# A change to a kernel

A Trainium2 kernel in raw Bass. Each change is traced through the code before it is run; then its result is given, and at the end why.

## The inputs

From the reference program:

~~~python
kernel_name = 'mk_vit_tower_d2_tok_img256_r4_a0c09e'
~~~

The reference program's inputs, by name, type and shape:

~~~text
x: float32 [8, 3, 128, 128]
L0_tok_Wp: float32 [768, 64]
L0_tok_bp: float32 [64]
L0_tok_W1: float32 [2, 64]
L0_tok_b1: float32 [64]
L0_tok_W2: float32 [64, 64]
L0_tok_b2: float32 [64]
L0_attn_Wq: float32 [512, 64]
L0_attn_Wk: float32 [64, 64]
L0_attn_Wv: float32 [64, 64]
L0_attn_Wo: float32 [64, 512]
L0_ffn_attention_mask: float32 [8, 1, 1, 1024]
L0_ffn_wr: float32 [64, 1]
L0_ffn_br: float32 [1]
L0_ffn_w1: float32 [64, 256]
L0_ffn_b1: float32 [256]
L0_ffn_w2: float32 [256, 64]
L0_ffn_b2: float32 [64]
L1_attn_edge_index: int32 [2, 16384]
L1_attn_edge_attr: float32 [16384, 3]
L1_attn_Wq: float32 [64, 64]
L1_attn_bq: float32 [64]
L1_attn_Wk: float32 [64, 64]
L1_attn_bk: float32 [64]
L1_attn_Wv: float32 [64, 64]
L1_attn_bv: float32 [64]
L1_attn_Wo: float32 [64, 64]
L1_attn_bo: float32 [64]
L1_attn_We: float32 [3, 8]
L1_attn_be: float32 [8]
L1_ffn_router_w: float32 [8, 64]
L1_ffn_w1: float32 [8, 64, 64]
L1_ffn_b1: float32 [8, 64]
L1_ffn_w2: float32 [8, 64, 64]
L1_ffn_b2: float32 [8, 64]
~~~

## The kernel

This version passes the check below. Parts that the changes do not touch are left out, as marked.

~~~python
import numpy as np
import concourse.bass as bass
from concourse import mybir
from contextlib import ExitStack
P = 128
BATCH, CH, SIDE, PATCH = 8, 3, 128, 16
NP = SIDE // PATCH
TOK = NP * NP
D = 64
HEADS = 8
HD = D // HEADS
EXPERTS = 8
HID = 4 * D
KX = CH * PATCH * PATCH // P
SC0 = 1.0 / float(np.sqrt(np.float32(8)))
SC0_INV = float(np.nextafter(np.float32(1) / np.float32(SC0), np.float32(4)))
FIELDS = {
    "first": [("Wp", P, KX * D), ("posW2", D + 2, D), ("posW1", 3, D), ("grid", 3, P)],
    "attn0": [("ident", P, P), ("Wq0", P, 4 * D), ("Wk0", P, D), ("WvT", D, 2 * D), ("WoT", P, 4 * D),
              ("col_idx", P, 1), ("row_pow", P, 2)],
    "mid": [("w1f", D, HID), ("w2f", P, HID // P * D), ("b2f", 1, D), ("ones_row", 1, P), ("wr", D, 1), ("br", P, 1),
            ("b1f", P, HID // P), ("eye2", P, TOK), ("earlier", P, TOK), ("Wq1", D, 2 * P), ("Wk1", D, 2 * P),
            ("Wv1", D, D), ("Wo1", D, D), ("bv_rep", P, D), ("bo_rep", P, D), ("We", 4, HEADS),
            ("bq1", P, 2), ("bk1", P, 2)],
    "moe": [("rwT", D, EXPERTS), ("w1e", D, EXPERTS * D), ("w2e", P, EXPERTS // 2 * D), ("b2e", EXPERTS, D),
            ("b1e", P, EXPERTS // 2), ("earlier8", P, EXPERTS * EXPERTS), ("sel3", 3 * EXPERTS, EXPERTS * D)],
}
def width(group):
    return sum(n for _, _, n in FIELDS[group])
def vit_tower(nc, I, packs, out):
# ... lines 31 to 34 left out
    ALU = mybir.AluOpType
    ACT = mybir.ActivationFunctionType
    X = mybir.AxisListType.X
    NT = BATCH * TOK
    SLOTS = NT // P
    HALF = NT // 2
    EDGES = I["L1_attn_edge_index"].shape[1]
    ROWE = EDGES // P
    KSEL = max(1, TOK // 2) - 1
    EPS = 1e-5
    WARM = 12
    EXPO = 127
    ABSENT = D * EXPO
    ctx = ExitStack()
    with ctx:
        def sb(name, shape, dt=fp32):
            return ctx.enter_context(nc.sbuf_tensor(name, shape, dt))
        def sem(name):
            return ctx.enter_context(nc.semaphore(name))
        pack = {g: sb(f"pack_{g}", [P, width(g)]) for g in FIELDS}
        at = {}
# ... lines 56 to 66 left out
        w1f, b2f, ones_row, wr, br, b1f = at["w1f"], at["b2f"], at["ones_row"], at["wr"], at["br"], at["b1f"]
        w2f = at["w2f"].rearrange("p (k d) -> p k d", d=D)
        eye2, earlier = at["eye2"], at["earlier"]
        WqP = at["Wq1"].rearrange("d (g n) -> d g n", g=2)
        WkP = at["Wk1"].rearrange("d (g n) -> d g n", g=2)
        Wv1, Wo1, bv_rep, bo_rep, WeB, bq1, bk1 = (at[n] for n in ("Wv1", "Wo1", "bv_rep", "bo_rep", "We", "bq1", "bk1"))
        rwT, b2e, b1e = at["rwT"], at["b2e"], at["b1e"]
        w1e = at["w1e"].rearrange("d (e f) -> d e f", f=D)
        w2e = at["w2e"].rearrange("p (q d) -> p q d", d=D)
        earlier8 = at["earlier8"].rearrange("p (e f) -> p e f", e=EXPERTS)
        Xt = sb("Xt", [P, 2, KX, HALF])
        warm = sb("warm", [P, 512], bf16)
        neg_half = sb("neg_half", [P, SLOTS])
# ... lines 80 to 84 left out
        G = sb("G", [D, HEADS, D])
# ... lines 86 to 104 left out
        xT = [sb(f"xT{i}", [P, NT]) for i in range(4)]
        res = [sb(f"res{i}", [P, SLOTS, D]) for i in range(4)]
# ... lines 107 to 116 left out
        tie = sb("tie", [P, SLOTS, TOK])
        ahead = sb("ahead", [P, SLOTS, TOK])
        rank = sb("rank", [P, SLOTS])
        gate = sb("gate", [P, SLOTS])
        qT1 = sb("qT1", [P, 2, NT])
        kT1 = sb("kT1", [P, 2, NT])
        vB = sb("vB", [P, BATCH, 4, 2 * (HD + 1)])
        top1 = sb("top1", [P, SLOTS, HEADS])
        E1 = sb("E1", [P, SLOTS, HEADS, TOK])
        ET = sb("ET", [P, SLOTS, 4, P])
        rden = sb("rden", [P, SLOTS, HEADS])
        ctxn = sb("ctxn", [P, SLOTS, D])
        ctxT = sb("ctxT", [D, NT])
        lg = sb("lg", [P, SLOTS, EXPERTS])
        lgd = sb("lgd", [P, SLOTS, EXPERTS])
        lgt = sb("lgt", [P, SLOTS, EXPERTS])
# ... lines 133 to 143 left out
        psum = ctx.enter_context(nc.psum_tensor("psum", [P, 8, 512], fp32))
        B = [psum[:, i, :] for i in range(8)]
# ... lines 146 to 148 left out
        s_warm, const_half, const_edge, const_l1, const_moe = (sem(n) for n in
                                                               ("warm_ready", "const_half", "const_edge", "const_l1", "const_moe"))
# ... lines 151 to 156 left out
        s_st, s_mv, s_var, s_rstd = sem("stats_done"), sem("meanvar_done"), sem("var_ready"), sem("rstd_ready")
        s_xn, s_xt, s_xt_ev, s_res = sem("xn_ready"), sem("xT_ps"), sem("xT_ready"), sem("res_ready")
        s_q0, s_q0_ev, s_v0, s_v0_ev = sem("q0_ps"), sem("q0_ready"), sem("v0_ps"), sem("v0_ready")
        s_sc0, s_mx0, s_sub0, s_exp0 = sem("scores0_ps"), sem("max0_done"), sem("shifted0"), sem("exp0_done")
        s_sum0, s_rinv, s_wos, s_wosd = sem("sum0_done"), sem("rinv_ready"), sem("wos_ready"), sem("wos3_ready")
        s_m0, s_m0_ev, s_o0 = sem("mix0_ps"), sem("mix0_ready"), sem("attn0_ps")
        s_wr, s_hid, s_gelu, s_y = sem("weights_ps"), sem("hid_ps"), sem("gelu_ready"), sem("ffn_ps")
        s_vec = sem("vector_step")
        s_q1, s_q1_ev, s_k1, s_k1_ev = sem("q1_ps"), sem("q1_ready"), sem("k1_ps"), sem("k1_ready")
        s_v1, s_v1_ev, s_h2b = sem("v1_ps"), sem("v1_ready"), sem("h2_bias_ready")
        s_sc1, s_mx1, s_sub1, s_exp1 = sem("scores1_ps"), sem("max1_done"), sem("shifted1"), sem("exp1_done")
        s_et, s_et_ev_a, s_et_ev_v, s_av = sem("ET_ps"), sem("ET_ready_act"), sem("ET_ready_dve"), sem("ctx_ps")
        s_ctx, s_ctxT, s_ctxT_ev, s_o1 = sem("ctx_ready"), sem("ctxT_ps"), sem("ctxT_ready"), sem("attn1_ps")
        s_lg, s_lgd, s_lgt, s_comb = sem("logits_ps"), sem("logit_gap"), sem("logit_tanh"), sem("comb_ready")
        s_eh, s_eg, s_cr, s_gs = sem("expert_hid_ps"), sem("expert_gelu"), sem("comb_rep_ps"), sem("expert_scaled")
        s_ct, s_ct_ev, s_fin, s_out_v, s_out_a = sem("combT_ps"), sem("combT_ready"), sem("moe_ps"), sem("out_dve"), sem("out_act")
        s_c3, s_c3_ev = sem("comb3T_ps"), sem("comb3T_ready")
        C3 = B[3][0:3 * EXPERTS, 0:NT // 2].bitcast(bf16)
        block = ctx.enter_context(nc.Block())
        def bc(ap, axis, n):
            u = ap.unsqueeze(axis)
            shape = list(u.shape)
            shape[axis] = n
            return u.broadcast_to(shape)
        @block.sync
        def _(sp):
            def load(dst, src, s):
                sp.dma_start(dst, src).then_inc(s, 16)
# ... lines 185 to 197 left out
        def _(pool):
            gp = nc.gpsimd
            gp.iota(iota16[:, :, :], [[1, 16], [0, P]], base=0, channel_multiplier=0,
                    allow_small_or_imprecise_dtypes=True).then_inc(const_edge, 1)
            gp.memset(neg_half[:, :], -0.5).then_inc(const_half, 1)
            pool.wait_ge(in_attn0, 16)
            gp.tensor_copy(row_pow[:, :], row_pow_f).then_inc(const_edge, 1)
            gp.tensor_copy(ident_h[:, :], ident).then_inc(const_moe, 1)
            gp.memset(biasP[:, :, :], 0.0).then_inc(const_l1, 1)
            gp.memset(attr[:, :], 1.0).then_inc(const_l1, 1)
            gp.memset(vB[:, :, :, :], 0.0).then_inc(const_l1, 1)
            pool.wait_ge(const_l1, 3)
            for u in range(2):
                gp.memset(vB[u * TOK:(u + 1) * TOK, :, :, u * (HD + 1) + HD:u * (HD + 1) + HD + 1], 1.0).then_inc(const_l1, 1)
                pool.wait_ge(const_l1, 4 + u)
            def power(k, c):
                n = 2 * k + c
                pool.wait_ge(s_var, n + 1)
                gp.tensor_tensor(rstd[:, k, 2 * c:2 * c + 2], var[:, k, 2 * c:2 * c + 2], neg_half[:, 0:2],
                                 ALU.pow).then_inc(s_rstd, 1)
            def residual(k, c):
                n = 2 * k + c
                pool.wait_ge(s_xn, n + 1)
                sl = slice(2 * c, 2 * c + 2)
                gp.tensor_tensor(res[k][:, sl, :], h[k][:, sl, :], xn[k][:, sl, 0, :], ALU.add).then_inc(s_res, 1)
            pool.wait_ge(const_half, 1)
            power(0, 0)
            power(0, 1)
            pool.wait_ge(s_edge, 1)
            gp.indirect_dma_start(out=attr[:, 0:3], out_offset=None, in_=I["L1_attn_edge_attr"],
                                  in_offset=bass.IndirectOffsetOnAxis(ap=edge_u[:, 0:1], axis=0)).then_inc(in_attr, 16)
            for s in range(SLOTS - 1):
                pool.wait_ge(s_rinv, s + 1)
                for u in range(2):
                    gp.tensor_tensor(WoS[:, s, 4 * u:4 * u + 4, :].rearrange("p (b n) d -> p b n d", b=2),
                                     bc(WoT[:, 2 * u:2 * u + 2, :], 1, 2),
                                     bc(top0[:, 2, s, 4 * u:4 * u + 4].rearrange("p (b n) -> p b n", b=2), 3, D),
                                     ALU.mult).then_inc(s_wos, 1)
            power(1, 0)
            power(1, 1)
            pool.wait_ge(in_moe, 16)
            gp.tensor_copy(sel3[:, :, :].rearrange("k q m -> k (q m)"), at["sel3"]).then_inc(const_moe, 1)
            residual(1, 0)
            residual(1, 1)
            power(2, 0)
            power(2, 1)
            for c in range(2):
                sl = slice(2 * c, 2 * c + 2)
                gp.tensor_tensor(res[2][:, sl, :], h[2][:, sl, :], bc(bo_rep, 1, 2), ALU.add).then_inc(s_h2b, 1)
            power(3, 0)
            power(3, 1)
# ... lines 249 to 251 left out
        def _(act):
            sc = nc.scalar
            act.dma_start(ids[:, :], I["L1_attn_edge_index"][1, :].rearrange("(p e) -> p e", p=P)).then_inc(in_ids, 16)
            for c in range(2):
                act.dma_start(Xt[:, c, KX // 2:KX, :], packs["x"][:, c, KX // 2:KX, :]).then_inc(in_x[c], 16)
            def layer_xT(k, c):
                n = 2 * k + c
                rows_ = P if k == 0 else D
                act.wait_ge(s_xt, n + 1)
                sc.activation(xT[k][0:rows_, c * HALF:(c + 1) * HALF], B[c][0:rows_, 0:HALF], ACT.Copy).then_inc(s_xt_ev, 1)
            act.wait_ge(s_posh, 1)
            sc.activation(posh[0:D, :], B[4][0:D, 0:P], ACT.Relu).then_inc(s_posh_ev, 1)
            for c in range(2):
                act.wait_ge(s_emb, c + 1)
                sc.activation(h[0][:, 2 * c:2 * c + 2, :].rearrange("p s d -> p (s d)"), B[2 + c][:, 0:P],
                              ACT.Copy).then_inc(s_h0, 1)
                if c == 0:
                    act.wait_ge(s_g, 1)
                    sc.activation(G[:, 0:HEADS:2, :], B[6][0:D, 0:256].rearrange("p (q c) -> p q c", c=D), ACT.Copy).then_inc(s_g_ev, 1)
                    sc.activation(G[:, 1:HEADS:2, :], B[5][0:D, 0:256].rearrange("p (q c) -> p q c", c=D), ACT.Copy).then_inc(s_g_ev, 1)
            for c in range(2):
                layer_xT(0, c)
                for u in range(2):
                    act.wait_ge(s_q0, 2 * c + u + 1)
                    bank = (B[4], B[5], B[6], B[2])[2 * c + u]
                    sc.activation(qT0[:, u, 4 * c:4 * c + 4, :, :].rearrange("p b q n -> p q b n"),
                                  bank[:, :].rearrange("p (q b n) -> p q b n", q=2, n=TOK), ACT.Copy).then_inc(s_q0_ev, 1)
            act.wait_ge(s_v0, 1)
            sc.activation(v0[:, :], B[3][:, :], ACT.Copy).then_inc(s_v0_ev, 1)
            for s in range(SLOTS):
                act.wait_ge(s_sub0, s + 1)
                sc.activation(E0[:, s, :, :], E0[:, s, :, :], ACT.Exp, scale=SC0).then_inc(s_exp0, 1)
            sc.preload_act_table(ACT.Gelu_apprx_tanh)
            act.wait_ge(in_mid, 16)
            sc.activation(bq_scaled[:, :], bq1, ACT.Copy, scale=SC0).then_inc(s_bq, 1)
            for c in range(2):
                act.wait_ge(s_m0, c + 1)
                bank = (B[6], B[2])[c]
                sc.activation(M0[:, 2 * c:2 * c + 2, :].rearrange("p s d -> p (s d)"), bank[:, 0:P], ACT.Copy).then_inc(s_m0_ev, 1)
            layer_xT(1, 0)
            layer_xT(1, 1)
            for c in range(2):
                act.wait_ge(s_hid, c + 1)
                for k in range(2):
                    sc.activation(hid[:, k, c * HALF:(c + 1) * HALF], B[4 + c][:, k * HALF:(k + 1) * HALF],
# ... lines 297 to 299 left out
            layer_xT(2, 1)
            act.wait_ge(s_bq, 1)
            for c in range(2):
                act.wait_ge(s_q1, c + 1)
                for g in range(2):
                    sc.activation(qT1[:, g, c * HALF:(c + 1) * HALF], B[4 + 2 * c][:, g * HALF:(g + 1) * HALF],
                                  ACT.Identity, bias=bq_scaled[:, g:g + 1], scale=SC0).then_inc(s_q1_ev, 1)
            def exp1(s):
                act.wait_ge(s_sub1, s + 1)
                sc.activation(E1[:, s, :, :], E1[:, s, :, :], ACT.Exp).then_inc(s_exp1, 1)
            def et_copy(s):
                act.wait_ge(s_et, s + 1)
                bank = B[(1, 2, 3, 6)[s]]
                sc.activation(ET[:, s, :, :].rearrange("p q n -> p (q n)"), bank[:, :], ACT.Copy).then_inc(s_et_ev_a, 1)
            exp1(0)
            exp1(1)
            et_copy(0)
            et_copy(1)
            exp1(2)
            exp1(3)
            et_copy(2)
            sc.preload_act_table(ACT.Gelu)
            for c in range(2):
                act.wait_ge(s_ctxT, c + 1)
                bank = (B[7], B[0])[c]
                sc.activation(ctxT[:, c * HALF:(c + 1) * HALF], bank[0:D, 0:HALF], ACT.Copy).then_inc(s_ctxT_ev, 1)
            layer_xT(3, 0)
            layer_xT(3, 1)
            act.wait_ge(in_moe, 16)
            for q in range(4):
                if q == 2:
                    act.wait_ge(s_lgd, 1)
                    sc.activation(lgt[:, :, :], lgd[:, :, :], ACT.Tanh).then_inc(s_lgt, 1)
                act.wait_ge(s_eh, q + 1)
                sc.activation(ge[:, q, :], B[4 + q][:, :], ACT.Gelu, bias=b1e[:, q:q + 1]).then_inc(s_eg, 1)
            act.wait_ge(s_ct, 1)
            sc.activation(combT[:, :], B[4][0:EXPERTS, :], ACT.Copy).then_inc(s_ct_ev, 1)
            act.wait_ge(s_fin, 1)
            act.wait_ge(s_out_v, 1)
            sc.activation(h[4][:, 2:4, :].rearrange("p s d -> p (s d)"), B[5][:, P:2 * P], ACT.Copy).then_inc(s_out_a, 1)
        @block.vector
        def _(dve):
            ve = nc.vector
            step = [0]
            def link(ins):
                step[0] += 1
                ins.then_inc(s_vec, 1)
                dve.wait_ge(s_vec, step[0])
# ... lines 348 to 360 left out
            def ln_stats(k, c):
                for s in (2 * c, 2 * c + 1):
                    ve.bn_stats(stats[:, k, s, :], h[k][:, s, :]).then_inc(s_st, 1)
                for s in (2 * c, 2 * c + 1):
                    dve.wait_ge(s_st, 4 * k + s + 1)
                    ve.bn_aggr(mv[:, k, s, :], stats[:, k, s, :]).then_inc(s_mv, 1)
                dve.wait_ge(s_mv, 4 * k + 2 * c + 2)
                ve.tensor_scalar(var[:, k, 2 * c:2 * c + 2], mv[:, k, 2 * c:2 * c + 2, 1], EPS, None,
                                 ALU.add).then_inc(s_var, 1)
            def ln_norm(k, c):
                dve.wait_ge(s_rstd, 2 * k + c + 1)
                for s in (2 * c, 2 * c + 1):
                    copies = 2 if k == 0 else 1
                    ins = ve.tensor_scalar(xn[k][:, s, 0:copies, :], bc(h[k][:, s, :], 1, copies), mv[:, k, s, 0:1],
                                           rstd[:, k, s:s + 1], ALU.subtract, ALU.mult)
                ins.then_inc(s_xn, 1)
# ... lines 377 to 386 left out
            link(ve.tensor_tensor(last[:, 2, :], last[:, 1, :], expo[:, :, 0], ALU.max))
            ve.tensor_scalar(last[:, 0, :], last[:, 2, :], float(D), col_idx, ALU.mult, ALU.add).then_inc(s_key, 1)
            def softmax0_shift(s):
                c, j = s // 2, s % 2
                S = psum[:, 4 * c:4 * c + 2, j * 256:(j + 1) * 256].rearrange("p u (q t) -> p u q t", t=TOK)
                top = top0[:, 0, s, :].rearrange("p (u q) -> p u q", u=2)
                dve.wait_ge(s_sc0, c + 1)
                ve.tensor_reduce(top, S, X, ALU.max).then_inc(s_mx0, 1)
                dve.wait_ge(s_mx0, s + 1)
                ve.tensor_tensor(E0[:, s, :, :].rearrange("p (u q) t -> p u q t", u=2), S, bc(top, 3, TOK),
                                 ALU.subtract).then_inc(s_sub0, 1)
            def softmax0_sum(s):
                dve.wait_ge(s_exp0, s + 1)
                ve.tensor_reduce(top0[:, 1, s, :], E0[:, s, :, :], X, ALU.add).then_inc(s_sum0, 1)
                dve.wait_ge(s_sum0, s + 1)
                ve.reciprocal(top0[:, 2, s, :], top0[:, 1, s, :]).then_inc(s_rinv, 1)
# ... lines 403 to 416 left out
            for u in range(2):
                ve.tensor_tensor(WoS[:, 3, 4 * u:4 * u + 4, :].rearrange("p (b n) d -> p b n d", b=2),
                                 bc(WoT[:, 2 * u:2 * u + 2, :], 1, 2),
                                 bc(top0[:, 2, 3, 4 * u:4 * u + 4].rearrange("p (b n) -> p b n", b=2), 3, D),
                                 ALU.mult).then_inc(s_wosd, 1)
            for c in range(2):
                dve.wait_ge(s_o0, c + 1)
                sl = slice(2 * c, 2 * c + 2)
                ve.tensor_tensor(h[1][:, sl, :], h[0][:, sl, :], (B[3], B[7])[c][:, 0:P].rearrange("p (s d) -> p s d", s=2),
                                 ALU.add).then_inc(s_h, 1)
                dve.wait_ge(s_h, c + 1)
                ln_stats(1, c)
# ... lines 429 to 446 left out
            dve.wait_ge(s_eb, 1)
            dve.wait_ge(const_l1, 1)
            ve.tensor_scalar(biasP[:, :, :].rearrange("j g (h k) -> j g h k", h=4)[:, :, :, HD:HD + 1].rearrange("j g h k -> j g (h k)"),
                             B[7][0:TOK, 448:456].rearrange("j (g h) -> j g h", g=2), edge[:, 1:2], None, ALU.mult).then_inc(s_biasP, 1)
            for c in range(2):
                dve.wait_ge(s_y, c + 1)
# ... lines 453 to 463 left out
            for g in range(2):
                ins = ve.tensor_scalar(kbias[:, g, :], B[7][:, 320 + g * TOK:320 + (g + 1) * TOK], bk1[:, g:g + 1],
                                       None, ALU.add)
            ins.then_inc(s_kb_ev, 1)
            dve.wait_ge(s_kb_ev, 1)
            for c in range(2):
                dve.wait_ge(s_k1, c + 1)
                for g in range(2):
                    ve.tensor_tensor(kT1[:, g, c * HALF:(c + 1) * HALF].rearrange("p (b n) -> p b n", n=TOK),
                                     B[5 + 2 * c][:, g * HALF:(g + 1) * HALF].rearrange("p (b n) -> p b n", n=TOK),
                                     bc(kbias[:, g, :], 1, 4), ALU.add).then_inc(s_k1_ev, 1)
            dve.wait_ge(const_l1, 5)
            def softmax1_shift(s):
                c, j = s // 2, s % 2
                S = psum[:, 4 * c:4 * c + 4, j * P:(j + 1) * P].rearrange("p q (g t) -> p q g t", t=TOK)
                top = top1[:, s, :].rearrange("p (q g) -> p q g", g=2)
                dve.wait_ge(s_sc1, c + 1)
                ve.tensor_reduce(top, S, X, ALU.max).then_inc(s_mx1, 1)
                dve.wait_ge(s_mx1, s + 1)
                ve.tensor_tensor(E1[:, s, :, :].rearrange("p (q g) t -> p q g t", g=2), S, bc(top, 3, TOK),
                                 ALU.subtract).then_inc(s_sub1, 1)
            for s in range(SLOTS):
                softmax1_shift(s)
            dve.wait_ge(s_v1, 1)
            for u in range(2):
                half = slice(u * TOK, (u + 1) * TOK)
                ins = ve.tensor_tensor(vB[half, :, :, u * (HD + 1):u * (HD + 1) + HD],
                                       B[0][half, :].rearrange("p (b q k) -> p b q k", b=BATCH, k=HD)[:, :, 4 * u:4 * u + 4, :],
                                       bc(bv_rep[half, :].rearrange("p (q k) -> p q k", k=HD)[:, 4 * u:4 * u + 4, :], 1, BATCH),
                                       ALU.add)
            ins.then_inc(s_v1_ev, 1)
            dve.wait_ge(s_et, 4)
            ve.tensor_copy(ET[:, 3, :, :].rearrange("p q n -> p (q n)"), B[6][:, :]).then_inc(s_et_ev_v, 1)
            for c in range(2):
                sl = slice(2 * c, 2 * c + 2)
                C = (B[4], B[5])[c][:, 0:2 * HEADS * (HD + 1)].rearrange("p (s q k) -> p s q k", s=2, k=HD + 1)
                dve.wait_ge(s_av, c + 1)
                link(ve.reciprocal(rden[:, sl, :], C[:, :, :, HD]))
                for g in range(2):
                    ins = ve.tensor_tensor(ctxn[:, sl, 32 * g:32 * g + 32].rearrange("p s (q k) -> p s q k", k=HD),
                                           C[:, :, g:HEADS:2, 0:HD], bc(rden[:, sl, g:HEADS:2], 3, HD), ALU.mult)
                ins.then_inc(s_ctx, 1)
            for c in range(2):
                sl = slice(2 * c, 2 * c + 2)
                dve.wait_ge(s_o1, c + 1)
                dve.wait_ge(s_h2b, c + 1)
                ve.tensor_tensor(h[3][:, sl, :], res[2][:, sl, :], (B[1], B[2])[c][:, 0:P].rearrange("p (s d) -> p s d", s=2),
                                 ALU.add).then_inc(s_h, 1)
                dve.wait_ge(s_h, 4 + c + 1)
                ln_stats(3, c)
            ln_norm(3, 0)
            ln_norm(3, 1)
            dve.wait_ge(s_lg, 1)
# ... lines 517 to 530 left out
            link(ve.tensor_scalar(esum[:, 1, :], esum[:, 0, :], 0.5, None, ALU.mult))
            ve.tensor_tensor(lgd[:, :, :], lg[:, :, :], bc(esum[:, 1, :], 2, EXPERTS), ALU.subtract).then_inc(s_lgd, 1)
            dve.wait_ge(s_lgt, 1)
            link(ve.tensor_scalar(sel, lgt[:, :, :].rearrange("p s e -> p (s e)"), 0.5, 0.5, ALU.mult, ALU.add))
            ve.scalar_tensor_tensor(comb[:, :, :].rearrange("p s e -> p (s e)"), erank[:, :], 2.0, sel,
                                    ALU.is_lt, ALU.mult).then_inc(s_comb, 1)
            dve.wait_ge(s_comb, 1)
            link(ve.tensor_copy(comb3[:, :, 0, :], comb[:, :, :]))
# ... lines 539 to 544 left out
            for q in range(4):
                dve.wait_ge(s_eg, q + 1)
                dve.wait_ge(s_cr, q + 1)
                ve.tensor_tensor(gs[:, q, :], ge[:, q, :], (B[2], B[1], B[0], B[3])[q][:, :], ALU.mult).then_inc(s_gs, 1)
            dve.wait_ge(s_fin, 1)
            ve.tensor_copy(h[4][:, 0:2, :].rearrange("p s d -> p (s d)"), B[5][:, 0:P]).then_inc(s_out_v, 1)
        @block.tensor
        def _(pe):
            mm = nc.tensor.matmul
            def tr(o, i, n):
                return nc.tensor.transpose(o, i, ident[0:n, 0:n])
            def keep_clock(bank, n):
                for _ in range(n):
                    mm(B[bank][:, :], lhsT=warm[:, 0:P], rhs=warm[:, :], start=True, stop=True)
            pe.wait_ge(s_warm, 1)
            keep_clock(0, WARM)
            pe.wait_ge(in_first, 16)
            mm(B[4][0:D, 0:P], lhsT=posW1, rhs=grid, start=True, stop=True).then_inc(s_posh, 1)
            def embed(c):
                pe.wait_ge(in_x[c], 32)
                for j in range(2):
                    o = B[2 + c][:, j * D:(j + 1) * D]
                    for q in range(KX):
                        mm(o, lhsT=Xt[:, c, q, j * P:(j + 1) * P], rhs=Wp[:, q, :], start=(q == 0), stop=False)
                    if c == 0 and j == 0:
                        pe.wait_ge(s_posh_ev, 1)
                        pe.wait_ge(s_warm, 2)
                    ins = mm(o, lhsT=posh[:, :], rhs=posW2, start=False, stop=True)
                ins.then_inc(s_emb, 1)
            def last_rows(k):
                pe.wait_ge(s_hot, k + 1)
                pe.wait_ge(const_edge, 2)
                for j in range(16 * k, 16 * k + 16):
                    ins = mm(B[7][:, 2 * j:2 * j + 2], lhsT=onehot[:, j, :], rhs=row_pow[:, :], start=True, stop=True)
                ins.then_inc(s_expo, 1)
            def layer_xT(k, c):
                pe.wait_ge(s_xn, 2 * k + c + 1)
                for j in range(2):
                    s = 2 * c + j
                    if k == 0:
                        ins = tr(B[c][:, j * P:(j + 1) * P], xn[k][:, s, :, :], P)
                    else:
                        ins = tr(B[c][0:D, j * P:(j + 1) * P], xn[k][:, s, 0, :], P)
                ins.then_inc(s_xt, 1)
# ... lines 589 to 597 left out
            def queries0(c):
                pe.wait_ge(s_xt_ev, c + 1)
                for u in range(2):
                    if c == 0 and u == 0:
                        pe.wait_ge(s_g_ev, 2)
                    if c == 1 and u == 0:
                        pe.wait_ge(s_h0, 2)
                    bank = (B[4], B[5], B[6], B[2])[2 * c + u]
                    for q in range(2):
                        ins = mm(bank[:, q * HALF:(q + 1) * HALF], lhsT=G[:, 4 * u + 2 * q:4 * u + 2 * q + 2, :],
                                 rhs=xT[0][0:D, c * HALF:(c + 1) * HALF], start=True, stop=True)
                    ins.then_inc(s_q0, 1)
# ... lines 610 to 632 left out
            pe.wait_ge(s_key, 1)
            tr(B[7][0:TOK, 256:256 + P], last[:, 0, :], P).then_inc(s_keyT, 1)
            scores0(1)
            pe.wait_ge(s_q0_ev, 4)
# ... lines 637 to 668 left out
            pe.wait_ge(in_attr, 16)
            tr(B[7][0:4, 256:256 + TOK], attr[:, :], TOK).then_inc(s_attrT, 1)
            for c in range(2):
                pe.wait_ge(s_xt_ev, 2 + c + 1)
                for k in range(2):
                    ins = mm(B[4 + c][:, k * HALF:(k + 1) * HALF], lhsT=w1f[:, k * P:(k + 1) * P],
# ... lines 675 to 680 left out
            pe.wait_ge(s_attrT_ev, 1)
            mm(B[7][0:TOK, 448:456], lhsT=attrT[:, :], rhs=WeB, start=True, stop=True).then_inc(s_eb, 1)
            for c in range(2):
                pe.wait_ge(s_gelu, 2 * c + 2)
# ... lines 685 to 699 left out
            for c in range(2):
                pe.wait_ge(s_xt_ev, 4 + c + 1)
                src = xT[2][0:D, c * HALF:(c + 1) * HALF]
                for g in range(2):
                    ins = mm(B[4 + 2 * c][:, g * HALF:(g + 1) * HALF], lhsT=WqP[:, g, :], rhs=src, start=True, stop=True)
                ins.then_inc(s_q1, 1)
                if c == 1:
                    pe.wait_ge(s_kb_ev, 1)
                for g in range(2):
                    ins = mm(B[5 + 2 * c][:, g * HALF:(g + 1) * HALF], lhsT=WkP[:, g, :], rhs=src, start=True, stop=True)
                ins.then_inc(s_k1, 1)
            def scores1(c):
                pe.wait_ge(s_q1_ev, 2 * c + 2 if c == 0 else 4)
                pe.wait_ge(s_k1_ev, 2 * c + 2)
                for j in range(2):
                    for g in range(2):
                        if c == 0:
                            keep_clock(4, 3)
                        col = (2 * j + g) * TOK
                        for hh in range(4):
                            rows_ = slice(32 * hh, 32 * hh + HD + 1)
                            for b in range(2):
                                tok = c * HALF + j * P + b * TOK
                                ins = mm(B[4 * c + hh][b * D:(b + 1) * D, col:col + TOK], lhsT=qT1[rows_, g, tok:tok + TOK],
                                         rhs=kT1[rows_, g, tok:tok + TOK], start=True, stop=True)
                ins.then_inc(s_sc1, 1)
            def values1():
                pe.wait_ge(s_sub1, 2)
                for b in range(BATCH):
                    for u in range(2):
                        ins = mm(B[0][u * D:(u + 1) * D, b * D:(b + 1) * D], lhsT=xT[2][0:D, b * TOK:(b + 1) * TOK],
                                 rhs=Wv1, start=True, stop=True)
                ins.then_inc(s_v1, 1)
            def probsT(s):
                pe.wait_ge(s_exp1, s + 1)
                bank = B[(1, 2, 3, 6)[s]]
                for q in range(4):
                    ins = tr(bank[:, q * P:(q + 1) * P], E1[:, s, 2 * q:2 * q + 2, :], P)
                ins.then_inc(s_et, 1)
            def context(c):
                for j in range(2):
                    s = 2 * c + j
                    if s < 3:
                        pe.wait_ge(s_et_ev_a, s + 1)
                    else:
                        pe.wait_ge(s_et_ev_v, 1)
                    for q in range(4):
                        for b in range(2):
                            col = (j * 4 + q) * 2 * (HD + 1)
                            ins = mm((B[4], B[5])[c][b * D:(b + 1) * D, col:col + 2 * (HD + 1)],
                                     lhsT=ET[:, s, q, b * TOK:(b + 1) * TOK], rhs=vB[:, 2 * s + b, q, :], start=True, stop=True)
                ins.then_inc(s_av, 1)
            scores1(0)
            scores1(1)
            values1()
            probsT(0)
            probsT(1)
            probsT(2)
            pe.wait_ge(s_v1_ev, 1)
            pe.wait_ge(s_sub1, 4)
            context(0)
            probsT(3)
            context(1)
            for c in range(2):
                pe.wait_ge(s_ctx, c + 1)
                for j in range(2):
                    ins = tr((B[7], B[0])[c][0:D, j * P:(j + 1) * P], ctxn[:, 2 * c + j, :], P)
                ins.then_inc(s_ctxT, 1)
            for c in range(2):
                pe.wait_ge(s_ctxT_ev, c + 1)
                for j in range(2):
                    s = 2 * c + j
                    ins = mm((B[1], B[2])[c][:, j * D:(j + 1) * D], lhsT=ctxT[:, s * P:(s + 1) * P], rhs=Wo1,
                             start=True, stop=True)
                ins.then_inc(s_o1, 1)
            pe.wait_ge(s_ctxT_ev, 2)
            keep_clock(0, 6)
            layer_xT(3, 0)
            layer_xT(3, 1)
            pe.wait_ge(in_moe, 16)
            pe.wait_ge(s_xt_ev, 8)
            for s in range(SLOTS):
                ins = mm(B[3][:, s * EXPERTS:(s + 1) * EXPERTS], lhsT=xT[3][0:D, s * P:(s + 1) * P], rhs=rwT,
                         start=True, stop=True)
            ins.then_inc(s_lg, 1)
            for q in range(4):
                mm(B[4 + q][:, :], lhsT=w1e[:, 2 * q:2 * q + 2, :], rhs=xT[3][0:D, :], start=True, stop=True).then_inc(s_eh, 1)
            keep_clock(2, 6)
            pe.wait_ge(s_comb, 2)
# ... lines 789 to 793 left out
            for q in range(4):
                mm((B[2], B[1], B[0], B[3])[q][:, :], lhsT=sel3[:, q, :], rhs=comb3T[:, :], start=True, stop=True).then_inc(s_cr, 1)
            pe.wait_ge(s_eg, 1)
            for s in range(SLOTS):
# ... lines 798 to 801 left out
            F = B[5]
# ... lines 803 to 813 left out
_OUTS = [((8, 64, 64), 'float32')]
def kernel(**inputs):
# ... lines 816 to 820 left out
    I = {name: _np.asarray(value) for name, value in inputs.items()}
    f4 = _np.float32
    def blocks(a, axis):
        a = _np.moveaxis(a, axis, -1)
        o = _np.zeros(a.shape[:-1] + (2, 4, 32), f4)
        o[..., :HD] = a.reshape(a.shape[:-1] + (2, 4, HD))
        return o.reshape(a.shape[:-1] + (2, P))
    n = _np.arange(NP, dtype=f4) / f4(NP - 1)
    t = _np.arange(P) % TOK
    grid = _np.stack([_np.tile(_np.repeat(n, NP), 2), _np.tile(_np.tile(n, NP), 2), _np.ones(P, f4)])
# ... lines 831 to 840 left out
    sel3[_np.arange(3 * EXPERTS), _np.tile(e8, 3)] = 1
    wo = I["L0_attn_Wo"].reshape(D, TOK, 2, 2, 2)
    fields = {
# ... lines 844 to 866 left out
        "Wo1": I["L1_attn_Wo"],
        "bv_rep": _np.broadcast_to(I["L1_attn_bv"], (P, D)),
        "bo_rep": _np.broadcast_to(I["L1_attn_bo"], (P, D)),
        "We": _np.concatenate([I["L1_attn_We"], I["L1_attn_be"][None]]),
        "bq1": bq,
        "bk1": blocks(I["L1_attn_bk"], 0).T,
        "rwT": I["L1_ffn_router_w"].T,
        "w1e": I["L1_ffn_w1"].transpose(1, 0, 2),
        "w2e": I["L1_ffn_w2"].reshape(EXPERTS // 2, P, D).transpose(1, 0, 2),
        "b2e": I["L1_ffn_b2"],
        "b1e": I["L1_ffn_b1"].reshape(EXPERTS // 2, P).T,
        "earlier8": _np.broadcast_to((e8 < e8[:, None]).astype(f4).reshape(-1), (P, EXPERTS * EXPERTS)),
        "sel3": sel3,
# ... lines 880 to 892 left out
    for name in list(arrays):
        a = arrays.pop(name)
        arrays[f"in_{name}_dram"] = a
        packs[name] = nc.dram_tensor(f"in_{name}_dram", a.shape, _mybir.dt.from_np(a.dtype), kind="ExternalInput").ap()
    args = {}
    for name in ("L1_attn_edge_index", "L1_attn_edge_attr"):
        a = _np.ascontiguousarray(I[name])
        arrays[f"in_{name}_dram"] = a
        args[name] = nc.dram_tensor(f"in_{name}_dram", a.shape, _mybir.dt.from_np(a.dtype), kind="ExternalInput").ap()
    outs = []
    for i, (shape, dtype) in enumerate(_OUTS):
        dt = _mybir.dt.from_np(_np.dtype(dtype))
        outs.append(nc.dram_tensor(f"out_{i}_dram", shape, dt, kind="ExternalOutput").ap())
# ... lines 906 to 909 left out
~~~

## The check

Each version is built for the chip and then run in the instruction-level simulator with its race detector on. The run must end, and the outputs must be finite and agree with the reference within bounds. A version can fail by a data race, a semaphore race, a deadlock, NaN or inf, wrong values, a read of memory that it has not written, or a refusal by the build. The simulator fills memory that was never written with NaN and refuses most reads of bytes that still belong to an earlier tile.

## Change 1, to the kernel above

~~~diff
--- before.py
+++ after.py
@@ -21,7 +21,7 @@
     "mid": [("w1f", D, HID), ("w2f", P, HID // P * D), ("b2f", 1, D), ("ones_row", 1, P), ("wr", D, 1), ("br", P, 1),
             ("b1f", P, HID // P), ("eye2", P, TOK), ("earlier", P, TOK), ("Wq1", D, 2 * P), ("Wk1", D, 2 * P),
             ("Wv1", D, D), ("Wo1", D, D), ("bv_rep", P, D), ("bo_rep", P, D), ("We", 4, HEADS),
-            ("bq1", P, 2), ("bk1", P, 2)],
+            ("bq1", P, 2), ("bk1", P, 2), ("pick", P, 2 * TOK)],
     "moe": [("rwT", D, EXPERTS), ("w1e", D, EXPERTS * D), ("w2e", P, EXPERTS // 2 * D), ("b2e", EXPERTS, D),
             ("b1e", P, EXPERTS // 2), ("earlier8", P, EXPERTS * EXPERTS), ("sel3", 3 * EXPERTS, EXPERTS * D)],
 }
@@ -70,6 +70,7 @@
         WqP = at["Wq1"].rearrange("d (g n) -> d g n", g=2)
         WkP = at["Wk1"].rearrange("d (g n) -> d g n", g=2)
         Wv1, Wo1, bv_rep, bo_rep, WeB, bq1, bk1 = (at[n] for n in ("Wv1", "Wo1", "bv_rep", "bo_rep", "We", "bq1", "bk1"))
+        pick = at["pick"].rearrange("p (g t) -> p g t", g=2)
         rwT, b2e, b1e = at["rwT"], at["b2e"], at["b1e"]
         w1e = at["w1e"].rearrange("d (e f) -> d e f", f=D)
         w2e = at["w2e"].rearrange("p (q d) -> p q d", d=D)
@@ -120,10 +121,10 @@
         gate = sb("gate", [P, SLOTS])
         qT1 = sb("qT1", [P, 2, NT])
         kT1 = sb("kT1", [P, 2, NT])
-        vB = sb("vB", [P, BATCH, 4, 2 * (HD + 1)])
-        top1 = sb("top1", [P, SLOTS, HEADS])
-        E1 = sb("E1", [P, SLOTS, HEADS, TOK])
-        ET = sb("ET", [P, SLOTS, 4, P])
+        vA = sb("vA", [P, SLOTS, HEADS, HD + 1])
+        negtop = sb("negtop", [P, SLOTS, 4, 32])
+        negT = sb("negT", [P, SLOTS, P])
+        ET = sb("ET", [P, SLOTS, HEADS, TOK])
         rden = sb("rden", [P, SLOTS, HEADS])
         ctxn = sb("ctxn", [P, SLOTS, D])
         ctxT = sb("ctxT", [D, NT])
@@ -164,8 +165,8 @@
         s_vec = sem("vector_step")
         s_q1, s_q1_ev, s_k1, s_k1_ev = sem("q1_ps"), sem("q1_ready"), sem("k1_ps"), sem("k1_ready")
         s_v1, s_v1_ev, s_h2b = sem("v1_ps"), sem("v1_ready"), sem("h2_bias_ready")
-        s_sc1, s_mx1, s_sub1, s_exp1 = sem("scores1_ps"), sem("max1_done"), sem("shifted1"), sem("exp1_done")
-        s_et, s_et_ev_a, s_et_ev_v, s_av = sem("ET_ps"), sem("ET_ready_act"), sem("ET_ready_dve"), sem("ctx_ps")
+        s_sc1, s_mx1, s_exp1, s_av = sem("scores1_ps"), sem("max1_done"), sem("exp1_done"), sem("ctx_ps")
+        s_nt, s_nt_a, s_nt_v, s_scT = sem("negT_ps"), sem("negT_ready_act"), sem("negT_ready_dve"), sem("scoresT_ps")
         s_ctx, s_ctxT, s_ctxT_ev, s_o1 = sem("ctx_ready"), sem("ctxT_ps"), sem("ctxT_ready"), sem("attn1_ps")
         s_lg, s_lgd, s_lgt, s_comb = sem("logits_ps"), sem("logit_gap"), sem("logit_tanh"), sem("comb_ready")
         s_eh, s_eg, s_cr, s_gs = sem("expert_hid_ps"), sem("expert_gelu"), sem("comb_rep_ps"), sem("expert_scaled")
@@ -205,11 +206,8 @@
             gp.tensor_copy(ident_h[:, :], ident).then_inc(const_moe, 1)
             gp.memset(biasP[:, :, :], 0.0).then_inc(const_l1, 1)
             gp.memset(attr[:, :], 1.0).then_inc(const_l1, 1)
-            gp.memset(vB[:, :, :, :], 0.0).then_inc(const_l1, 1)
-            pool.wait_ge(const_l1, 3)
-            for u in range(2):
-                gp.memset(vB[u * TOK:(u + 1) * TOK, :, :, u * (HD + 1) + HD:u * (HD + 1) + HD + 1], 1.0).then_inc(const_l1, 1)
-                pool.wait_ge(const_l1, 4 + u)
+            gp.memset(vA[:, :, :, HD:HD + 1], 1.0).then_inc(const_l1, 1)
+            gp.memset(negtop[:, :, :, :], 0.0).then_inc(const_l1, 1)
             def power(k, c):
                 n = 2 * k + c
                 pool.wait_ge(s_var, n + 1)
@@ -305,19 +303,17 @@
                     sc.activation(qT1[:, g, c * HALF:(c + 1) * HALF], B[4 + 2 * c][:, g * HALF:(g + 1) * HALF],
                                   ACT.Identity, bias=bq_scaled[:, g:g + 1], scale=SC0).then_inc(s_q1_ev, 1)
             def exp1(s):
-                act.wait_ge(s_sub1, s + 1)
-                sc.activation(E1[:, s, :, :], E1[:, s, :, :], ACT.Exp).then_inc(s_exp1, 1)
-            def et_copy(s):
-                act.wait_ge(s_et, s + 1)
-                bank = B[(1, 2, 3, 6)[s]]
-                sc.activation(ET[:, s, :, :].rearrange("p q n -> p (q n)"), bank[:, :], ACT.Copy).then_inc(s_et_ev_a, 1)
-            exp1(0)
-            exp1(1)
-            et_copy(0)
-            et_copy(1)
-            exp1(2)
-            exp1(3)
-            et_copy(2)
+                c, j = s // 2, s % 2
+                S = psum[:, 4 * c:4 * c + 4, j * P:(j + 1) * P].rearrange("p q (g t) -> p q g t", t=TOK)
+                act.wait_ge(s_mx1, 2 * c + 2)
+                if c == 1:
+                    act.wait_ge(s_nt_v, 1)
+                act.wait_ge(s_scT, 2 * c + 2)
+                sc.activation(ET[:, s, :, :].rearrange("p (g q) t -> p q g t", g=2), S, ACT.Exp).then_inc(s_exp1, 1)
+            act.wait_ge(s_nt, 1)
+            sc.activation(negT[:, 0:2, :].rearrange("p s n -> p (s n)"), B[0][:, HALF:2 * HALF], ACT.Copy).then_inc(s_nt_a, 1)
+            for s in range(SLOTS):
+                exp1(s)
             sc.preload_act_table(ACT.Gelu)
             for c in range(2):
                 act.wait_ge(s_ctxT, c + 1)
@@ -467,47 +463,35 @@
             ins.then_inc(s_kb_ev, 1)
             dve.wait_ge(s_kb_ev, 1)
             for c in range(2):
+                if c == 1:
+                    dve.wait_ge(s_v1, 1)
+                    dve.wait_ge(const_l1, 3)
+                    ve.tensor_tensor(vA[:, :, :, 0:HD], B[3][:, 0:HALF].rearrange("p (s h k) -> p s h k", s=SLOTS, k=HD),
+                                     bc(bv_rep.rearrange("p (h k) -> p h k", k=HD), 1, SLOTS), ALU.add).then_inc(s_v1_ev, 1)
                 dve.wait_ge(s_k1, c + 1)
                 for g in range(2):
                     ve.tensor_tensor(kT1[:, g, c * HALF:(c + 1) * HALF].rearrange("p (b n) -> p b n", n=TOK),
                                      B[5 + 2 * c][:, g * HALF:(g + 1) * HALF].rearrange("p (b n) -> p b n", n=TOK),
                                      bc(kbias[:, g, :], 1, 4), ALU.add).then_inc(s_k1_ev, 1)
-            dve.wait_ge(const_l1, 5)
-            def softmax1_shift(s):
+            for s in range(SLOTS):
                 c, j = s // 2, s % 2
                 S = psum[:, 4 * c:4 * c + 4, j * P:(j + 1) * P].rearrange("p q (g t) -> p q g t", t=TOK)
-                top = top1[:, s, :].rearrange("p (q g) -> p q g", g=2)
                 dve.wait_ge(s_sc1, c + 1)
-                ve.tensor_reduce(top, S, X, ALU.max).then_inc(s_mx1, 1)
-                dve.wait_ge(s_mx1, s + 1)
-                ve.tensor_tensor(E1[:, s, :, :].rearrange("p (q g) t -> p q g t", g=2), S, bc(top, 3, TOK),
-                                 ALU.subtract).then_inc(s_sub1, 1)
-            for s in range(SLOTS):
-                softmax1_shift(s)
-            dve.wait_ge(s_v1, 1)
-            for u in range(2):
-                half = slice(u * TOK, (u + 1) * TOK)
-                ins = ve.tensor_tensor(vB[half, :, :, u * (HD + 1):u * (HD + 1) + HD],
-                                       B[0][half, :].rearrange("p (b q k) -> p b q k", b=BATCH, k=HD)[:, :, 4 * u:4 * u + 4, :],
-                                       bc(bv_rep[half, :].rearrange("p (q k) -> p q k", k=HD)[:, 4 * u:4 * u + 4, :], 1, BATCH),
-                                       ALU.add)
-            ins.then_inc(s_v1_ev, 1)
-            dve.wait_ge(s_et, 4)
-            ve.tensor_copy(ET[:, 3, :, :].rearrange("p q n -> p (q n)"), B[6][:, :]).then_inc(s_et_ev_v, 1)
+                ve.tensor_reduce(negtop[:, s, :, 0:2], S, X, ALU.max, negate=True).then_inc(s_mx1, 1)
+            dve.wait_ge(s_nt, 2)
+            ve.tensor_copy(negT[:, 2:4, :].rearrange("p s n -> p (s n)"), B[4][:, HALF:2 * HALF]).then_inc(s_nt_v, 1)
             for c in range(2):
                 sl = slice(2 * c, 2 * c + 2)
-                C = (B[4], B[5])[c][:, 0:2 * HEADS * (HD + 1)].rearrange("p (s q k) -> p s q k", s=2, k=HD + 1)
+                C = (B[0], B[1])[c][:, 0:2 * HEADS * (HD + 1)].rearrange("p (s q k) -> p s q k", s=2, k=HD + 1)
                 dve.wait_ge(s_av, c + 1)
                 link(ve.reciprocal(rden[:, sl, :], C[:, :, :, HD]))
-                for g in range(2):
-                    ins = ve.tensor_tensor(ctxn[:, sl, 32 * g:32 * g + 32].rearrange("p s (q k) -> p s q k", k=HD),
-                                           C[:, :, g:HEADS:2, 0:HD], bc(rden[:, sl, g:HEADS:2], 3, HD), ALU.mult)
-                ins.then_inc(s_ctx, 1)
+                ve.tensor_tensor(ctxn[:, sl, :].rearrange("p s (q k) -> p s q k", k=HD),
+                                 C[:, :, :, 0:HD], bc(rden[:, sl, :], 3, HD), ALU.mult).then_inc(s_ctx, 1)
             for c in range(2):
                 sl = slice(2 * c, 2 * c + 2)
                 dve.wait_ge(s_o1, c + 1)
                 dve.wait_ge(s_h2b, c + 1)
-                ve.tensor_tensor(h[3][:, sl, :], res[2][:, sl, :], (B[1], B[2])[c][:, 0:P].rearrange("p (s d) -> p s d", s=2),
+                ve.tensor_tensor(h[3][:, sl, :], res[2][:, sl, :], (B[2], B[3])[c][:, 0:P].rearrange("p (s d) -> p s d", s=2),
                                  ALU.add).then_inc(s_h, 1)
                 dve.wait_ge(s_h, 4 + c + 1)
                 ln_stats(3, c)
@@ -708,13 +692,20 @@
                 for g in range(2):
                     ins = mm(B[5 + 2 * c][:, g * HALF:(g + 1) * HALF], lhsT=WkP[:, g, :], rhs=src, start=True, stop=True)
                 ins.then_inc(s_k1, 1)
+                if c == 0:
+                    pe.wait_ge(s_xt_ev, 6)
+                    for b in range(BATCH):
+                        half, col = b % 2 * D, b // 2 * D
+                        ins = mm(B[3][half:half + D, col:col + D], lhsT=xT[2][0:D, b * TOK:(b + 1) * TOK], rhs=Wv1,
+                                 start=True, stop=True)
+                    ins.then_inc(s_v1, 1)
             def scores1(c):
                 pe.wait_ge(s_q1_ev, 2 * c + 2 if c == 0 else 4)
                 pe.wait_ge(s_k1_ev, 2 * c + 2)
+                if c == 0:
+                    pe.wait_ge(s_v1_ev, 1)
                 for j in range(2):
                     for g in range(2):
-                        if c == 0:
-                            keep_clock(4, 3)
                         col = (2 * j + g) * TOK
                         for hh in range(4):
                             rows_ = slice(32 * hh, 32 * hh + HD + 1)
@@ -723,42 +714,50 @@
                                 ins = mm(B[4 * c + hh][b * D:(b + 1) * D, col:col + TOK], lhsT=qT1[rows_, g, tok:tok + TOK],
                                          rhs=kT1[rows_, g, tok:tok + TOK], start=True, stop=True)
                 ins.then_inc(s_sc1, 1)
-            def values1():
-                pe.wait_ge(s_sub1, 2)
-                for b in range(BATCH):
-                    for u in range(2):
-                        ins = mm(B[0][u * D:(u + 1) * D, b * D:(b + 1) * D], lhsT=xT[2][0:D, b * TOK:(b + 1) * TOK],
-                                 rhs=Wv1, start=True, stop=True)
-                ins.then_inc(s_v1, 1)
-            def probsT(s):
-                pe.wait_ge(s_exp1, s + 1)
-                bank = B[(1, 2, 3, 6)[s]]
-                for q in range(4):
-                    ins = tr(bank[:, q * P:(q + 1) * P], E1[:, s, 2 * q:2 * q + 2, :], P)
-                ins.then_inc(s_et, 1)
+            def maxT(c):
+                pe.wait_ge(s_mx1, 2 * c + 2)
+                for j in range(2):
+                    ins = tr(B[4 * c][:, HALF + j * P:HALF + (j + 1) * P], negtop[:, 2 * c + j, :, :].rearrange("p q k -> p (q k)"), P)
+                ins.then_inc(s_nt, 1)
+            def scoresT(c):
+                if c == 0:
+                    pe.wait_ge(s_nt_a, 1)
+                else:
+                    pe.wait_ge(s_nt_v, 1)
+                for j in range(2):
+                    s = 2 * c + j
+                    for g in range(2):
+                        col = (2 * j + g) * TOK
+                        for hh in range(4):
+                            rows_ = slice(32 * hh, 32 * hh + HD + 1)
+                            for b in range(2):
+                                tok = s * P + b * TOK
+                                mm(B[4 * c + hh][b * D:(b + 1) * D, col:col + TOK], lhsT=kT1[rows_, g, tok:tok + TOK],
+                                   rhs=qT1[rows_, g, tok:tok + TOK], start=True, stop=False)
+                        for hh in range(4):
+                            rows_ = slice(32 * hh, 32 * hh + 2)
+                            for b in range(2):
+                                ins = mm(B[4 * c + hh][b * D:(b + 1) * D, col:col + TOK], lhsT=pick[rows_, g, :],
+                                         rhs=negT[rows_, s, b * TOK:(b + 1) * TOK], start=False, stop=True)
+                    ins.then_inc(s_scT, 1)
             def context(c):
+                pe.wait_ge(s_exp1, 2 * c + 2)
                 for j in range(2):
                     s = 2 * c + j
-                    if s < 3:
-                        pe.wait_ge(s_et_ev_a, s + 1)
-                    else:
-                        pe.wait_ge(s_et_ev_v, 1)
-                    for q in range(4):
+                    for hh in range(HEADS):
                         for b in range(2):
-                            col = (j * 4 + q) * 2 * (HD + 1)
-                            ins = mm((B[4], B[5])[c][b * D:(b + 1) * D, col:col + 2 * (HD + 1)],
-                                     lhsT=ET[:, s, q, b * TOK:(b + 1) * TOK], rhs=vB[:, 2 * s + b, q, :], start=True, stop=True)
+                            col = (j * HEADS + hh) * (HD + 1)
+                            half = slice(b * D, (b + 1) * D)
+                            ins = mm(B[c][half, col:col + HD + 1], lhsT=ET[half, s, hh, :], rhs=vA[half, s, hh, :],
+                                     start=True, stop=True)
                 ins.then_inc(s_av, 1)
             scores1(0)
             scores1(1)
-            values1()
-            probsT(0)
-            probsT(1)
-            probsT(2)
-            pe.wait_ge(s_v1_ev, 1)
-            pe.wait_ge(s_sub1, 4)
+            maxT(0)
+            scoresT(0)
+            maxT(1)
+            scoresT(1)
             context(0)
-            probsT(3)
             context(1)
             for c in range(2):
                 pe.wait_ge(s_ctx, c + 1)
@@ -769,7 +768,7 @@
                 pe.wait_ge(s_ctxT_ev, c + 1)
                 for j in range(2):
                     s = 2 * c + j
-                    ins = mm((B[1], B[2])[c][:, j * D:(j + 1) * D], lhsT=ctxT[:, s * P:(s + 1) * P], rhs=Wo1,
+                    ins = mm((B[2], B[3])[c][:, j * D:(j + 1) * D], lhsT=ctxT[:, s * P:(s + 1) * P], rhs=Wo1,
                              start=True, stop=True)
                 ins.then_inc(s_o1, 1)
             pe.wait_ge(s_ctxT_ev, 2)
@@ -870,6 +869,7 @@
         "We": _np.concatenate([I["L1_attn_We"], I["L1_attn_be"][None]]),
         "bq1": bq,
         "bk1": blocks(I["L1_attn_bk"], 0).T,
+        "pick": (r[:, None, None] % 32 == _np.arange(2)[:, None]).astype(f4) * _np.ones(TOK, f4),
         "rwT": I["L1_ffn_router_w"].T,
         "w1e": I["L1_ffn_w1"].transpose(1, 0, 2),
         "w2e": I["L1_ffn_w2"].reshape(EXPERTS // 2, P, D).transpose(1, 0, 2),
~~~

### Trace

1. Hunks in order.
- `FIELDS["mid"]` gains `pick` [P, 128]; it is viewed as `p g t`.
- SBUF: `vB`, `top1`, `E1` leave; `vA`, `negtop`, `negT` come; `ET` becomes [P, 4, 8, 64].
- Semaphores: `s_sub1`, `s_et*` leave; `s_nt`, `s_nt_a`, `s_nt_v`, `s_scT` come.
- Pool: the `vB` memsets and their waits on `const_l1` leave; memsets of `vA[..., HD]` and `negtop` come.
- ACT: `exp1` reads PSUM and writes `ET`; a copy of B[0] to `negT` is added.
- DVE: `vA` is formed from B[3]; the negated max goes to `negtop`; B[4] is copied to `negT`; context is read from B[0], B[1]; attention output from B[2], B[3].
- PE: values go to B[3]; `maxT` and `scoresT` are new; `context` uses 64-row operands; the output projection uses B[2], B[3].
- Host: `pick` is built from `r`.

2. Space. Per partition, 2304 + 128 + 8192 bytes leave and 1152 + 2048 + 2048 + 512 arrive. The total falls.

3. Host `pick`: `r[:, None, None] % 32 == arange(2)[:, None]` gives (P, 2, 1), and times `ones(TOK)` gives (P, 2, 64), with pick[p, g, :] = 1 where p % 32 = g. The definition of `r` and the pack and load code are left out; 128 rows of `arange(P)` fit the use.

4. Pool counts. `const_l1` now receives biasP 1, attr 2, vA 3, negtop 4. The printed waits are 1 and 3; the wait for 5 is gone, so none is unreachable. Does the DVE write of `negtop[:, s, :, 0:2]` follow the whole-tile memset, given that no printed wait asks for 4? The memset stands ahead of `power(0, 0)` in the Pool stream, which increments `s_rstd`. The Trainium skill (GPSIMD) says a core proceeds to the next instruction once its own share is finished, and that an instruction completes only when all eight cores are done. So a completed `power` means every core finished its part of the memset. `ln_norm` waits `dve.wait_ge(s_rstd, 2 * k + c + 1)` long before layer 1. The write is ordered.

5. The removed `pool.wait_ge(const_l1, 3)` also stood between the `attr` memset and the indirect DMA into `attr[:, 0:3]`. Is that pair still ordered? The Pool stream now reaches the DMA through `power(0, 0)`, `power(0, 1)` and `pool.wait_ge(s_edge, 1)`. Having issued `power` does not itself prove that the memset landed. The edge index needs the PE transpose `s_keyT`. That transpose sits just before `scores0(1)`; the queries it depends on go through `s_xt_ev`, `s_xn` and `s_rstd`, so a chain from a completed `power` to `s_edge` exists if layer-0 work precedes the transpose on PE or DVE. The calls and the producer of `s_edge` are left out. The shape of the code supports the chain, but this place stays partly open.

6. Values. For b = 0, 1, 7 the outputs are B[3] rows 0, 64, 64 and columns 0, 0, 192. That is slot b // 2, half b % 2, matching `"p (s h k)"`. Is B[3] free? `pe.wait_ge(s_xt_ev, 6)` means xT[2] is complete, which follows h[2] for both halves and so the FFN readers. DVE reads at c == 1 after `s_v1`; `scores1(0)`, which rewrites B[3], waits `s_v1_ev`. No cycle arises: PE raises `s_v1` before anything that needs `s_v1_ev`, and ACT evacuates xT(2, 1) before q1.

7. `vA`: DVE writes columns 0..7, the memset column 8. DVE waits `const_l1` 3, and PE inherits that through `s_v1_ev`. All bytes are written before `context`.

8. Max path. `S` is [P, 4, 2, 64]; the reduction gives [P, 4, 2] into `negtop[:, s, :, 0:2]`, so flat column 32q + g holds minus the max. Columns 2..31 are zero from the memset. The transpose puts it in row 32q + g, column query. `maxT(0)` writes B[0] columns 256..511 after `s_mx1` 2, when both slots have been reduced; DVE then reads only banks 4 to 7. `maxT(1)` writes B[4] after `s_mx1` 4. ACT reads B[0] after `s_nt` 1, DVE reads B[4] after `s_nt` 2, and PE returns to each set after `s_nt_a` or `s_nt_v`. No bank is shared in time.

9. `scoresT`. For s = 0, g = 0, eight matmuls with `start=True` write bank hh, half b, columns 0..63; then eight with `start=False` add `pick` times `negT`. Could a start clear an open group? The Trainium skill (PSUM) makes the cleared region one bank by the quadrants written. The two halves use different quadrants, the four hh different banks, and g = 1 starts only after g = 0 is closed. Last trip, s = 3, g = 1: banks 4..7, columns 192..255. The row tile is 32hh in both members and each bank sees one row tile. Both operands start at partition 32hh. The sum is score[query, key] − max[query], laid out as [key, query].

10. `exp1`: waits on `s_scT` are 2, 2, 4, 4; each `scoresT` call gives two increments. `ET` view `(g q)` puts head 4g + q, agreeing with `blocks` (2, 4, HD). While ACT reads banks 0..3, PE writes 4..7.

11. `context(0)` writes B[0] after `s_exp1` 2 and `context(1)` B[1] after 4. The reader of B[0] and writer of B[1] are on separate banks. Rows b*64 and output half b*64 give different row tiles but different quadrants, which the PSUM page measures as clean. Columns end at 15·9 + 9 = 144, as C expects. Heads are in natural order, so `ctxn` needs no stride.

12. Later banks. Transposes go to B[7] after exp of slots 2 and 3 and B[0] after `s_ctx` 2. Projection goes to B[2], B[3], last read by exp. `layer_xT(3, 1)` into B[1] waits xn[3], after all C reads. The logits in B[3] wait `s_xt_ev` 8, after h[3] was formed from B[3]; `keep_clock(2, 6)` likewise follows the B[2] read.

13. Weighing. Indices, bank ownership and semaphore counts close. Riskiest is the indirect DMA over `attr` after its memset, whose ordering now leans on `pool.wait_ge(s_edge, 1)` with a partly hidden chain; the `negtop` write closes by the `s_rstd` wait. The forecast is a pass, with a data race at `attr` as the alternative.

Verdict before the run: it passes the check (chance of passing: 80 in 100).

### Result

The version passed the check.

## Why change 1 passed

A near version failed with a data race:

~~~text
PsumBankConflict: PSUM bank conflict (core 0): PE WRITE(psum) and the earlier Activation READ(psum) both use PSUM bank 0, partitions 0-31, and nothing orders them: the earlier instruction is Activation instruction #37 and engine PE is only synchronized with Activation instructions through #35.
Prior Instruction I-188 : ACT Activation wait:S[scoresT_ps]>=2 out=[dt.float32@ET_set+512:[[2048, 128], [64, 4], [256, 2], [1, 64]]] in=[dt.float32@psum_set+128:[[4096, 128], [512, 4], [1, 128]], 0, 1, 0] func=ActivationFunctionType.Exp  update:S[exp1_done]++1
[cut]
~~~

From that version to this one:

~~~diff
--- before.py
+++ after.py
@@ -167,5 +167,5 @@
         s_v1, s_v1_ev, s_h2b = sem("v1_ps"), sem("v1_ready"), sem("h2_bias_ready")
         s_sc1, s_mx1, s_exp1, s_av = sem("scores1_ps"), sem("max1_done"), sem("exp1_done"), sem("ctx_ps")
-        s_nt, s_nt_a, s_nt_v, s_st = sem("negT_ps"), sem("negT_ready_act"), sem("negT_ready_dve"), sem("scoresT_ps")
+        s_nt, s_nt_a, s_nt_v, s_scT = sem("negT_ps"), sem("negT_ready_act"), sem("negT_ready_dve"), sem("scoresT_ps")
         s_ctx, s_ctxT, s_ctxT_ev, s_o1 = sem("ctx_ready"), sem("ctxT_ps"), sem("ctxT_ready"), sem("attn1_ps")
         s_lg, s_lgd, s_lgt, s_comb = sem("logits_ps"), sem("logit_gap"), sem("logit_tanh"), sem("comb_ready")
@@ -309,5 +309,5 @@
                 if c == 1:
                     act.wait_ge(s_nt_v, 1)
-                act.wait_ge(s_st, 2 * c + 2)
+                act.wait_ge(s_scT, 2 * c + 2)
                 sc.activation(ET[:, s, :, :].rearrange("p (g q) t -> p q g t", g=2), S, ACT.Exp).then_inc(s_exp1, 1)
             act.wait_ge(s_nt, 1)
@@ -740,5 +740,5 @@
                                 ins = mm(B[4 * c + hh][b * D:(b + 1) * D, col:col + TOK], lhsT=pick[rows_, g, :],
                                          rhs=negT[rows_, s, b * TOK:(b + 1) * TOK], start=False, stop=True)
-                    ins.then_inc(s_st, 1)
+                    ins.then_inc(s_scT, 1)
             def context(c):
                 pe.wait_ge(s_exp1, 2 * c + 2)
~~~

The easiest place to break was the gate in front of `exp1`. `act.wait_ge(s_scT, 2 * c + 2)` must be met by `scoresT` alone. `ins.then_inc(s_scT, 1)` sits in the j loop, so each call gives two increments and the waits run 2, 2, 4, 4.

The near version bound that semaphore to `s_st`, a name already bound by `s_st, s_mv, s_var, s_rstd = sem("stats_done"), ...`. The later binding wins when the engine blocks run, so every `ve.bn_stats(...).then_inc(s_st, 1)` also counted on `scoresT_ps`. `ln_stats` with k = 0 to 2 gives 12 such increments before the layer 1 attention, so `scoresT_ps>=2` was already met. The message's Activation #37 is the slot 1 exponential (`ET_set+512`, `psum_set+128`), released without `scoresT`.

PE was ordered only through Activation #35, likely the `negT` copy that raises `s_nt_a`. The conflicting PE write is not printed in full; likely it is a `scoresT(0)` matmul into bank 0. The rule comes from the message and the PSUM page: two engines on one bank and quadrant must be ordered.

With the separate name, PE's writes precede the exponentials, and `pe.wait_ge(s_exp1, 2 * c + 2)` orders the later bank 0 writes. Whether a chip run is clean: not run.

The trace in hindsight. Step 10 decided it by recounting `s_scT`: waits 2, 2, 4, 4 against two increments per call. It did not ask whether another instruction increments that semaphore, which is where the near version broke.

Step 11 is false in "different row tiles but different quadrants, which the PSUM page measures as clean". The clean runs there pair two different engines. For two TensorE writes the page quotes AWS that different row tiles cannot access one PSUM bank at the same time, and its measured errors are within one bank and quadrant. The new `context` does this in `B[c]`; on a chip it stays open.

Step 5 rested on left-out lines; the `attr` race it feared did not appear in the simulator. Step 3 assumed `r`; the pass supports it.

To carry over. When a change adds a semaphore under a Python name, check that the name is not already bound in the same function, and list every `then_inc` on it before trusting the wait's count.
